# A change to a kernel

A Trainium2 kernel in raw Bass. Each change is traced through the code before it is run; then its result is given, and at the end why.

## The inputs

The reference program's inputs, by name, type and shape:

~~~text
x: float32 [2, 512, 128]
ctx_1024: float32 [2, 154, 128]
mask_BxSxS2_bk0: bool [2, 512, 154]
L0_xattn_Wq: float32 [128, 128]
L0_xattn_bq: float32 [128]
L0_xattn_Wk: float32 [128, 128]
L0_xattn_bk: float32 [128]
L0_xattn_Wv: float32 [128, 128]
L0_xattn_bv: float32 [128]
L0_xattn_Wo: float32 [128, 128]
L0_xattn_bo: float32 [128]
L0_ffn_gate_w: float32 [8, 128]
L0_ffn_ln_w: float32 [128]
L0_ffn_ln_b: float32 [128]
L0_ffn_fc1s: float32 [8, 512, 128]
L0_ffn_b1s: float32 [8, 512]
L0_ffn_fc2s: float32 [8, 128, 512]
L0_ffn_b2s: float32 [8, 128]
L1_xattn_W_attn: float32 [128, 256]
L1_ffn_Wr: float32 [128, 32]
L1_ffn_br: float32 [32]
L1_ffn_Wg_s: float32 [128, 64]
L1_ffn_bg_s: float32 [64]
L1_ffn_Wu_s: float32 [128, 64]
L1_ffn_bu_s: float32 [64]
L1_ffn_Wd_s: float32 [64, 128]
L1_ffn_bd_s: float32 [128]
L1_ffn_Wg: float32 [32, 128, 64]
L1_ffn_bg: float32 [32, 64]
L1_ffn_Wu: float32 [32, 128, 64]
L1_ffn_bu: float32 [32, 64]
L1_ffn_Wd: float32 [32, 64, 128]
L1_ffn_bd: float32 [32, 128]
~~~

## The kernel

This version passes the check below. Parts that the changes do not touch are left out, as marked.

~~~python
from contextlib import ExitStack
import numpy as np
import concourse.bass as bass
from concourse import mybir
P = 128
D = 128
B, S = 2, 512
T = B * S // P
TB = T // B
SK = 154
SH = SK // 2
HEADS, DH = 16, 8
# ... lines 13 to 18 left out
COMBOS = 2 * B
# ... lines 20 to 22 left out
QUADS = 2 * COMBOS
# ... lines 24 to 51 left out
VGROUPS = ((0, 4), (4, HBLK))
# ... lines 53 to 65 left out
def maxes(cc, part):
    return part + 1 if cc == 0 else 2 + PARTS * (cc - 1) + part + 1
# ... lines 68 to 76 left out
def build(nc, x_d, ctx2_d, mask_d, watt_d, pack_d, rows_d, gate_d, fc1_d, fc2_d, wout_d, wr_d, rec_d,
          bd_d, out_d):
    with ExitStack() as ctx:
# ... lines 80 to 96 left out
        bank = ctx.enter_context(nc.psum_tensor("bank", [P, 8, 512], F32))
# ... lines 98 to 159 left out
        osb = sb("osb", [P, S])
# ... lines 161 to 188 left out
        esel = osb[:, :].bitcast(BF16)
# ... lines 190 to 202 left out
        mT_psum mT_ready score_psum exp_done pv_done osb_ready aq_psum att_ready at_psum attT_ready proj_psum xbo_ready
        pad_zero ones_ready sm_filled x1_ready x1T_psum x1T_ready logit_psum lgsub_ready lgexp_ready sc_ready screp_ready srep_psum srep_ready
# ... lines 205 to 213 left out
        Z = {n: sem(n) for n in names}
# ... lines 215 to 257 left out
        def _(pool):
# ... lines 259 to 314 left out
            pool.wait_ge(Z["pv_done"], len(ROUNDS) * COMBOS)
# ... lines 316 to 343 left out
            for _ in ("x2", "x3"):
                rsqrt(shifts=True)
                rsqrt()
            for n in range(SPLITS, PAIRS):
                split(n)
        @block.vector
        def _(dve):
            chain = [0]
            def link(ins):
                chain[0] += 1
                ins.then_inc(Z["dve_chain"], 1)
                dve.wait_ge(Z["dve_chain"], chain[0])
            norms = [0]
            def measure(src, t0, twice=False):
                h = norms[0] % 2
                norms[0] += 1
                for i in range(TB):
                    ins = dve.bn_stats(stats[:, h, i, :], src[:, t0 + i, :])
                link(ins)
                return aggregate(norms[0], twice)
            def aggregate(n, twice=False):
                h = (n - 1) % 2
                for i in range(TB):
                    ins = dve.bn_aggr(mv[:, h, i, :], stats[:, h, i, :])
                link(ins)
                dve.tensor_scalar(negmean[:, h], mv[:, h, :, 0], -1.0, None, ALU.mult)
                dve.tensor_scalar_add(vareps[:, h], mv[:, h, :, 1], EPS).then_inc(Z["var_ready"], 1)
                if twice:
                    dve.tensor_scalar(vtwice[:, h], mv[:, h, :, 1], 1.0 + EPS, EPS * EPS, ALU.mult, ALU.add)\
                        .then_inc(Z["twice_var"], 1)
                return n
            def center(n, src, dst, t0, done):
                h = (n - 1) % 2
                dve.wait_ge(Z["rstd_ready"], n)
                for i in range(TB):
                    dve.tensor_scalar(dst[:, t0 + i, :], src[:, t0 + i, :], mv[:, h, i, 0:1], rstd[:, h, i:i + 1],
                                      ALU.subtract, ALU.mult).then_inc(Z[done], 1)
            def norm(src, dst, t0, done):
                center(measure(src, t0), src, dst, t0, done)
            dve.wait_ge(L["x0"], 16)
            norm(x, xn, 0, "xn_ready")
            dve.wait_ge(L["pack"], 16)
            def k_lo(g):
                dve.wait_ge(Z["khi_ready"], g + 1)
                low = kh[2 * QW:3 * QW, g, :, :].rearrange("p b k -> p (b k)")
                dve.scalar_tensor_tensor(low, keys_bank(g)[2 * QW:3 * QW, :], const("bk")[2 * QW:3 * QW, g:g + 1], f32(low),
                                         ALU.add, ALU.subtract).then_inc(Z["klo_ready"], 1)
            def q_lo(cc):
                dve.wait_ge(Z["qhi_ready"], cc + 1)
                low = qs[QW:2 * QW, cc % QSLOTS, :]
                dve.scalar_tensor_tensor(low, bank[QW:2 * QW, 6, :], const("bq")[QW:2 * QW, cc % 4:cc % 4 + 1], f32(low),
                                         ALU.add, ALU.subtract).then_inc(Z["qlo_ready"], 1)
            def maxima(cc, part):
                at = cc // 2 % 2 * TB
                dve.wait_ge(Z["rough_done"], maxes(cc, part))
                if cc == 0:
                    dst = smax[:, 2 * part:2 * part + 2, 0:HQ]
                    src = flat[:, 3 * 512 * part:3 * 512 * part + 2 * HALF].rearrange("p (t h k) -> p t h k", t=2, h=HQ)
                else:
                    pair, kind = divmod(part, 3)
                    at, h0 = at + 2 * pair, cc % 2 * QW
                    if kind < 2:
                        dst = smax[:, at + kind, h0:h0 + 3]
                        src = bank[:, kind, 0:3 * SK].rearrange("p (h k) -> p h k", h=3)
                    else:
                        dst = smax[:, at:at + 2, h0 + 3]
                        src = bank[:, 2, 0:2 * SK].rearrange("p (t k) -> p t k", t=2)
                dve.tensor_reduce(dst, src, AX.X, ALU.max).then_inc(Z["max_done"], 1)
            def normalise(c, part=None):
                g = c % 2
                dve.wait_ge(Z["aq_psum"], c + 1 + (part or 0))
# ... lines 415 to 421 stand in the diff
                dve.tensor_tensor(to, turned_[:, :, 0:2 * DH].rearrange("p n (h d) -> p n h d", h=2),
                                  rden[:, 4 * i0:4 * i1, :, None].broadcast_to([P, n, 2, DH]), ALU.mult)\
                    .then_inc(Z["att_ready"], 1)
            def residual(b, c0=0, c1=S):
                dve.wait_ge(Z["proj_psum"], b + 1 + (c0 > 0))
                dve.wait_ge(Z["xbo_ready"], 1)
                v = x1[:, b * TB:(b + 1) * TB, :].rearrange("p t d -> p (t d)")[:, c0:c1]
                dve.tensor_tensor(v, bank[:, 4 if c0 else 6 + b, c0:c1], v, ALU.add).then_inc(Z["x1_ready"], 1)
            k_lo(0)
            dve.wait_ge(Z["klo_ready"], 1)
            dve.wait_ge(Z["pad_zero"], 3)
            dve.tensor_tensor(*expansion(0)).then_inc(Z["k_first"], 1)
            k_lo(1)
            def logit_bank(b):
                return bank[:, (2, 6)[b], 0:TB * E0].rearrange("p (t e) -> p t e", t=TB)
            def gate_shift(b, n):
                ts, h = slice(b * TB, (b + 1) * TB), (n - 1) % 2
                link(dve.tensor_tensor(lg[:, ts], mv[:, h, :, 0, None].broadcast_to([P, TB, E0]),
                                       gsum[:, None, :].broadcast_to([P, TB, E0]), ALU.mult))
                dve.wait_ge(Z["logit_psum"], b + 1)
                link(dve.tensor_tensor(lg[:, ts], logit_bank(b), lg[:, ts], ALU.add))
                dve.wait_ge(Z["rstd_ready"], n)
                link(dve.tensor_tensor(lg[:, ts], lg[:, ts], rstd[:, h, :, None].broadcast_to([P, TB, E0]), ALU.mult))
                link(dve.tensor_reduce(small[:, 0, ts], lg[:, ts], AX.X, ALU.max))
                dve.tensor_tensor(lg[:, ts], lg[:, ts], small[:, 0, ts, None].broadcast_to([P, TB, E0]), ALU.subtract)\
                    .then_inc(Z["lgsub_ready"], 1)
            def gate_scores(b):
                ts = slice(b * TB, (b + 1) * TB)
                dve.wait_ge(Z["lgexp_ready"], b + 1)
                link(dve.tensor_reduce(small[:, 1, ts], lg[:, ts], AX.X, ALU.add))
                link(dve.reciprocal(small[:, 2, ts], small[:, 1, ts]))
                dve.tensor_tensor(sc[:, ts], lg[:, ts], small[:, 2, ts, None].broadcast_to([P, TB, E0]), ALU.mult)\
                    .then_inc(Z["sc_ready"], 1)
                dve.wait_ge(Z["sc_ready"], b + 1)
                dve.tensor_copy(screp[:, ts], sc[:, ts, :, None].broadcast_to([P, TB, E0, P // E0]))\
                    .then_inc(Z["screp_ready"], 1)
            q_lo(0)
            k_lo(2)
            maxima(0, 0)
            maxima(0, 1)
            k_lo(3)
            q_lo(1)
            dve.wait_ge(L["x1"], 16)
            second = measure(x, TB)
            maxima(1, 0)
            q_lo(2)
            maxima(1, 1)
            maxima(1, 2)
            maxima(1, 3)
            center(second, x, xn, TB, "xn_ready")
            maxima(1, 4)
            maxima(1, 5)
            maxima(2, 0)
            maxima(2, 1)
            maxima(2, 2)
            q_lo(3)
            maxima(2, 3)
            maxima(2, 4)
            maxima(2, 5)
            maxima(3, 0)
            maxima(3, 1)
            maxima(3, 2)
            q_lo(4)
            maxima(3, 3)
            maxima(3, 4)
            maxima(3, 5)
            maxima(4, 0)
            maxima(4, 1)
            q_lo(5)
            maxima(4, 2)
            maxima(4, 3)
            maxima(4, 4)
            maxima(4, 5)
            maxima(5, 0)
            maxima(5, 1)
            maxima(5, 2)
            maxima(5, 3)
            q_lo(6)
            maxima(5, 4)
            maxima(5, 5)
            maxima(6, 0)
            q_lo(7)
            maxima(6, 1)
            maxima(6, 2)
            normalise(0)
            maxima(6, 3)
            maxima(6, 4)
            maxima(6, 5)
            maxima(7, 0)
            maxima(7, 1)
            maxima(7, 2)
            maxima(7, 3)
            maxima(7, 4)
            normalise(1)
            maxima(7, 5)
            dve.wait_ge(L["mask"], 16)
            dve.tensor_scalar(keep[:, :, :], mask[:, :, :], 0.0, None, ALU.is_equal).then_inc(Z["keep_ready"], 1)
            dve.wait_ge(L["late"], 48)
            dve.tensor_copy(trib[:, :], const("tri")).then_inc(Z["consts_ready"], 1)
            dve.tensor_copy(groupb[:, :], const("group")).then_inc(Z["consts_ready"], 1)
            residual(0)
# ... lines 523 to 533 stand in the diff
                residual(1, a * S // 2, (a + 1) * S // 2)
                dve.wait_ge(Z["x1_ready"], 2 + a)
                for i in (2 * a, 2 * a + 1):
# ... lines 537 to 542 stand in the diff
            for k, shift in enumerate(SHIFTS):
                dve.tensor_scalar(junk[:, :], srep[:, :], const("cand0") if k == 0 else cand[:, :].bitcast(F32),
                                  0.0, ALU.is_ge, ALU.add, accum_out=count[:, :]).then_inc(Z["count_ready"], 1)
                dve.wait_ge(Z["count_ready"], k + 1)
                dve.tensor_scalar(okb[:, :], count[:, :], CAP - 0.5, None, ALU.is_ge).then_inc(Z["ok_ready"], 1)
                jg = const("jg")[:, k:k + 1] if k <= EXACT else None
                if 1 <= k < EXACT:
                    link(dve.tensor_scalar(base[:, :], cand[:, :], jg, None, ALU.add))
                elif k == EXACT:
                    dve.tensor_scalar(prefix[:, :], cand[:, :], jg, None, ALU.add).then_inc(Z["prefix_ready"], 1)
                dve.wait_ge(Z["nok_psum"], k + 1)
                nok = bank[:, 7, 0:1]
                if k < EXACT:
                    dve.tensor_scalar(cand[:, :], nok, float(1 << shift), base[:, :] if k else const("jf")[:, 0:1],
                                      ALU.mult, ALU.add).then_inc(Z["cand_ready"], 1)
                    dve.wait_ge(Z["cand_ready"], k + 1)
                    continue
                last = k + 1 == len(SHIFTS)
                if not last:
                    dve.tensor_scalar(delta[:, 0:1], nok, float(1 << shift), const("jf")[:, k:k + 1], ALU.mult, ALU.add)\
                        .then_inc(Z["delta_ready"], 1)
                dve.tensor_scalar(delta[:, 1:2], nok, -1.0, float(1 << shift), ALU.add, ALU.mult)\
                    .then_inc(Z["delta_ready"], 1)
                dve.wait_ge(Z["delta_ready"], 2 * (k - EXACT) + (1 if last else 2))
                dve.wait_ge(Z["prefix_ready"], k - EXACT + 1)
                if not last:
                    dve.tensor_tensor(cand[:, :], prefix[:, :], delta[:, 0:1], ALU.bitwise_or)\
                        .then_inc(Z["cand_ready"], 1)
                dve.tensor_tensor(prefix[:, :], prefix[:, :], delta[:, 1:2], ALU.bitwise_or)\
                    .then_inc(Z["prefix_ready"], 1)
                if not last:
                    dve.wait_ge(Z["cand_ready"], k + 1)
            dve.wait_ge(Z["thr_psum"], 1)
            link(dve.tensor_copy(thr[:, :], bank[:, 6, 0:P].rearrange("p (e j) -> p e j", e=E0)[:, :, 0]))
            tb = thr[:, None, :].broadcast_to([P, T, E0])
            dve.tensor_tensor(gteq[:, 0], sc[:, :, :], tb, ALU.is_gt).then_inc(Z["gteq_ready"], 1)
            dve.tensor_tensor(gteq[:, 1], sc[:, :, :], tb, ALU.is_equal).then_inc(Z["gteq_ready"], 1)
            dve.wait_ge(Z["pre_psum"], 2)
            upto = bank[:, 6, 0:T * E0].rearrange("p (t e) -> p t e", t=T)
            link(dve.scalar_tensor_tensor(work[:, 0], upto, float(CAP), gteq[:, 1], ALU.is_lt, ALU.mult))
            link(dve.tensor_tensor(work[:, 1], work[:, 0], gteq[:, 0], ALU.add))
            dve.wait_ge(Z["pre_ready"], 1)
            link(dve.scalar_tensor_tensor(work[:, 2], upto, float(CAP), pre[:, :, :], ALU.min, ALU.add))
            dve.scalar_tensor_tensor(slot[:, :, :], work[:, 2], -NOSLOT, work[:, 1], ALU.add, ALU.mult)\
                .then_inc(Z["slot_ready"], 1)
            dve.wait_ge(Z["slot_ready"], 1)
            def picks(g, t):
                n = E0 // 2
                dve.tensor_tensor(pick[:, t, g * n:(g + 1) * n, :], const("iota")[:, None, :].broadcast_to([P, n, P]),
                                  slot[:, t, g * n:(g + 1) * n, None].broadcast_to([P, n, P]), ALU.is_equal)\
                    .then_inc(Z["pick_ready"], 1)
            def picks_turned(e):
                for b in range(B):
                    if b and e >= 2:
                        low_out(e - 2)
                    dve.wait_ge(Z["slotb_psum"], 2 * e + b + 1)
                    dve.tensor_scalar(pickT[:, e, b * S:(b + 1) * S], bank[:, 5, :], const("row"), None, ALU.is_equal)\
                        .then_inc(Z["pickT_ready"], 1)
            def slot_scores(g):
                dve.wait_ge(Z["w_psum"], g + 1)
                n = E0 // 2
                dve.tensor_copy(wslot[:, g * n:(g + 1) * n], bank[:, 1, 0:n]).then_inc(Z["w_ready"], 1)
            def low_out(e):
                dve.wait_ge(Z["ohi_ready"], e + 1)
                dve.scalar_tensor_tensor(olo[:, e, :], bank[:, 4, 0:D], wslot[:, e:e + 1], f32(ohi[:, e, :]),
                                         ALU.mult, ALU.subtract).then_inc(Z["olo_ready"], 1)
            for t in range(T):
                picks(0, t)
            for e in range(E0):
                picks_turned(e)
                if e in (1, E0 // 2):
                    slot_scores(2 * e // E0)
# ... lines 615 to 726 left out
        def _(act):
# ... lines 728 to 746 left out
            def values(b, r):
                if b and r == 0:
                    act.wait_ge(Z["vaug_ready"], 4 * b)
                i0, i1 = VGROUPS[r]
                act.wait_ge(Z["v_psum"], 2 * b + r + 1)
                act.copy(vraw[:, i0:i1, :].rearrange("p i d -> p (i d)"), bank[:, 6, 0:(i1 - i0) * P])\
# ... lines 753 to 761 left out
            def outputs(c, c0=0, c1=S):
# ... lines 763 to 765 left out
                act.copy(osb[:, c0:c1], bank[:, 5, c0:c1]).then_inc(Z["osb_ready"], 1)
# ... lines 767 to 770 left out
            def gate_input(b):
                act.wait_ge(Z["x1T_psum"], b + 1)
                act.copy(xnT[:, b * S:(b + 1) * S], bank[:, b, :]).then_inc(Z["x1T_ready"], 1)
            def gate_exp(b):
                act.wait_ge(Z["lgsub_ready"], b + 1)
                v = lg[:, b * TB:(b + 1) * TB, :]
                act.activation(v, v, ACT.Exp).then_inc(Z["lgexp_ready"], 1)
# ... lines 778 to 789 left out
                act.wait_ge(Z["score_psum"], n + 1)
                if n >= RING:
                    cm, im = divmod(n - RING, NBLK)
                    act.wait_ge(Z["pv_done"], len(ROUNDS) * cm + ROUND_OF[ORDER[cm][im]] + 1)
                act.activation(pT[:, n % RING, :], bank[:, 3 + n % 2, :], ACT.Exp, scale=float(DH) ** -0.5)\
                    .then_inc(Z["exp_done"], 1)
            keys(3)
            queries(1)
            act.wait_ge(L["late"], 48)
            indicators(act.copy, 0)
            minus_max(0)
            queries(2)
            exponents(0, 0)
            exponents(0, 1)
            values(0, 0)
            exponents(0, 2)
            values(0, 1)
            exponents(0, 3)
            turned(1)
            exponents(0, 4)
            minus_max(1)
            queries(3)
            exponents(0, 5)
            exponents(0, 6)
            exponents(0, 7)
            queries(4)
            exponents(0, 8)
            queries(5)
            exponents(0, 9)
            minus_max(2)
            minus_max(3)
            exponents(1, 0)
            exponents(1, 1)
            exponents(1, 2)
            exponents(1, 3)
            exponents(1, 4)
            outputs(0)
            queries(6)
            exponents(1, 5)
            exponents(1, 6)
            exponents(1, 7)
            exponents(1, 8)
            minus_max(4)
            minus_max(5)
            queries(7)
            exponents(1, 9)
            exponents(2, 0)
            exponents(2, 1)
            exponents(2, 2)
            values(1, 0)
            outputs(1)
            exponents(2, 3)
            exponents(2, 4)
            values(1, 1)
            exponents(2, 5)
            exponents(2, 6)
            exponents(2, 7)
            exponents(2, 8)
            minus_max(6)
            minus_max(7)
            exponents(2, 9)
            exponents(3, 0)
            with_bias(0)
            exponents(3, 1)
            exponents(3, 2)
            exponents(3, 3)
            outputs(2)
            exponents(3, 4)
            exponents(3, 5)
            exponents(3, 6)
            exponents(3, 7)
# ... lines 861 to 873 stand in the diff
                act.wait_ge(Z["twice_ready"], 2 * b + 2)
                act.wait_ge(Z["x1_ready"], 1 + 2 * b)
                center(x1, xn, b * TB, b, "yh_ready", rtwice, shtwice)
            act.wait_ge(Z["cw_psum"], 1)
            act.copy(cwa[:, :, :].rearrange("p b d -> p (b d)"), bank[0:SH, 0, 0:B * D])
            act.copy(cwb[:, :, :].rearrange("p b d -> p (b d)"), bank[0:SH, 0, B * D:2 * B * D])\
                .then_inc(Z["cw_ready"], 1)
            act.wait_ge(Z["yh_ready"], T)
            act.copy(yhi[:, :, :], xn[:, :, :]).then_inc(Z["yhi_ready"], 1)
            act.wait_ge(Z["sc_ready"], 2)
            act.copy(schl[:, :, 0:E0], sc[:, :, :]).then_inc(Z["schi_ready"], 1)
            act.copy(esel[:, :].rearrange("p (e j) -> p e j", e=E0), ident[:, 0:E0, None].broadcast_to([P, E0, P]))\
                .then_inc(Z["esel_ready"], 1)
            for b in range(B):
                act.wait_ge(Z["shift_ready"], 2 * b + 2)
                center(x1, res, b * TB, b, "res_ready", rplus, shift)
            act.wait_ge(Z["warm_done"], 1)
            act.activation(warm[:, :], neghalf[:, 0:1], ACT.Gelu_apprx_tanh).then_inc(Z["warm_done"], 1)
            act.wait_ge(Z["pre_psum"], 1)
            act.copy(pre[:, :, :].rearrange("p t e -> p (t e)"), bank[:, 7, 0:T * E0]).then_inc(Z["pre_ready"], 1)
            for b in range(B):
                act.wait_ge(Z["slotT_psum"], b + 1)
                if b == 0:
                    act.wait_ge(Z["cleared"], 2)
                act.copy(slotT[0:E0, b * S:(b + 1) * S], bank[0:E0, 6 + b, :]).then_inc(Z["slotT_ready"], 1)
            def gathered(g):
                act.wait_ge(Z["gath_psum"], g + 1)
                for c0, c1 in ((0, P), (P, S)):
                    act.activation(ygT[:, g * S + c0:g * S + c1], bank[:, 0, c0:c1], ACT.Identity, bias=const("ln_b"),
                                   scale=const("ln_w")).then_inc(Z["ygT_ready"], 1)
            def gathered_scores(g):
                cs = slice(g * S, (g + 1) * S)
                act.wait_ge(Z["wrow_psum"], g + 1)
                act.copy(wrow[:, cs], bank[0:2 * E0, 1, :]).then_inc(Z["wrow_ready"], 1)
            def high_out(e):
                act.wait_ge(Z["fc2_psum"], e + 1)
                act.wait_ge(Z["w_ready"], 1 + 2 * e // E0)
                act.activation(ohi[:, e, :], bank[:, 4, 0:D], ACT.Copy, scale=wslot[:, e:e + 1])\
                    .then_inc(Z["ohi_ready"], 1)
            gathered(0)
            for e in range(E0):
                if e >= 2:
                    high_out(e - 2)
                act.wait_ge(Z["fc1_psum"], e + 1)
                for f in range(FT):
                    act.activation(hid[:, e % 2, f, :], bank[:, 2 + e % 2, f * P:(f + 1) * P], ACT.Gelu_apprx_tanh,
                                   bias=b1[:, e, f:f + 1]).then_inc(Z["hid_ready"], 1)
                if e == 0:
                    gathered_scores(0)
                if e == 3:
                    gathered(1)
                    gathered_scores(1)
            high_out(E0 - 2)
            high_out(E0 - 1)
            for b in range(B):
                act.wait_ge(Z["scat_psum"], b + 1)
                act.copy(xnT[:, b * S:(b + 1) * S], bank[:, 6 + b, :]).then_inc(Z["scT_ready"], 1)
            act.wait_ge(Z["shift_ready"], 5)
            center(x2, xn, 0, 0, "y2a_ready")
            for b in range(B):
                act.wait_ge(Z["y2T_psum"], b + 1)
                act.copy(xnT[:, b * S:(b + 1) * S], bank[:, 6 + b, :]).then_inc(Z["y2T_ready"], 1)
            def exponents(b, i0, i1):
                act.wait_ge(Z["negmax_ready"], b + 1)
                for t in range(b * TB + i0, b * TB + i1):
                    act.activation(sm[:, t, :], sm[:, t, :], ACT.Exp, bias=negmax[:, t:t + 1],
                                   accum_out=ssum[:, t:t + 1]).then_inc(Z["p1_ready"], 1)
            def turned_exponents(b):
                act.wait_ge(Z["p1T_psum"], b + 1)
                act.copy(pTa[:, b, :], bank[0:SH, b, :]).then_inc(Z["p1T_ready"], 1)
                act.copy(pTb[:, b, :], bank[0:SH, 3 + 2 * b, :]).then_inc(Z["p1T_ready"], 1)
# ... lines 945 to 999 left out
        def _(pe):
            def turn(dst, src, n=P):
                return pe.transpose(dst, src, ident[0:n, 0:n])
            def idle_work(n, to):
                moving = pack[:, PACK["tri"][0]:PACK["group"][1]].bitcast(BF16)
                for _ in range(n):
                    pe.matmul(bank[:, to, :], onesb[:, :], moving, start=True, stop=True)
# ... lines 1007 to 1015 left out
            def early_work(n, to):
                for _ in range(n):
                    pe.matmul(bank[:, to, :], onesb[:, :], onesb[:, None, :].broadcast_to([P, 4, P]), start=True, stop=True)
            pe.wait_ge(Z["consts_ready"], 3)
            early_work(14, 7)
# ... lines 1021 to 1030 left out
            def turned(b):
                take6(Z["xnT_ready"], b + 1)
                pe.wait_ge(Z["xn_ready"], TB * (b + 1))
                for i in range(TB):
                    ins = turn(bank[:, 6, i * P:(i + 1) * P], xn[:, b * TB + i, :])
# ... lines 1036 to 1044 left out
            def values(b, r):
# ... lines 1046 to 1048 left out
                i0, i1 = VGROUPS[r]
                for i in range(i0, i1):
                    o = (P * i) % SK
                    ins = pe.matmul(bank[:, 6, (i - i0) * D:(i - i0 + 1) * D], ctx2[:, b, o:o + P], wv,
                                    start=True, stop=True)
                ins.then_inc(Z["v_psum"], 1)
            def rough(cc, part):
                def one(to, t, k0, k1):
                    return pe.matmul(to, qs[0:3 * QW, cc % QSLOTS, t * P:(t + 1) * P], ks[0:3 * QW, cc, k0:k1],
                                     start=True, stop=True)
                if part == 0:
                    pe.wait_ge(Z["qlo_ready"], cc + 1)
                    pe.wait_ge(*((Z["expanded"], cc) if cc else (Z["k_first"], 1)))
                if cc == 0:
                    if part:
                        pe.wait_ge(Z["klo_ready"], 2)
                        pe.wait_ge(Z["gsum_ready"], 1)
                    for t, parts in ((0, ((0, 512), (512, HALF))), (1, ((HALF, 1024), (1024, 2 * HALF)))):
                        for k0, k1 in parts:
                            ins = one(flat[:, 3 * 512 * part + k0:3 * 512 * part + k1], 2 * part + t,
                                      k0 - t * HALF, k1 - t * HALF)
                else:
                    before = maxes(cc, part - 3) if part > 2 else maxes(cc - 1, part + 3) if cc > 1 else maxes(0, 1)
                    pe.wait_ge(Z["max_done"], before)
                    pair, kind = divmod(part, 3)
                    if kind < 2:
                        ins = one(bank[:, kind, 0:3 * SK], 2 * pair + kind, 0, 3 * SK)
                    else:
                        for t in range(2):
                            ins = one(bank[:, 2, t * SK:(t + 1) * SK], 2 * pair + t, 3 * SK, HALF)
                ins.then_inc(Z["rough_done"], 1)
            def maxima(cc, both=False):
                take7(Z["mT_ready"], cc + 1 + both)
                pe.wait_ge(Z["max_done"], maxes(cc + both, PARTS - 1 if cc else 1))
                q0, q1 = (0, QW + HQ) if both else (cc % 2 * QW, cc % 2 * QW + HQ)
                for i in range(TB):
                    ins = turn(bank[0:q1 - q0, 7, i * P:(i + 1) * P], smax[:, cc // 2 % 2 * TB + i, q0:q1])
                ins.then_inc(Z["mT_psum"], 1)
            def scores(c, i):
                n = c * NBLK + i
                q, j = divmod(ORDER[c][i], HBLK)
                cc = 2 * c + q
                if n >= 2:
                    pe.wait_ge(Z["exp_done"], n - 1)
                if all(blk // HBLK != q for blk in ORDER[c][:i]):
                    pe.wait_ge(Z["mT_ready"], cc + 1)
                    pe.wait_ge(Z["qlo_ready"], cc + 1)
                    pe.wait_ge(*((Z["expanded"], cc) if cc else (Z["k_first"], 1)))
                pe.matmul(bank[:, 3 + n % 2, :], ks[0:KQ, cc, j * P:(j + 1) * P], qs[0:KQ, cc % QSLOTS, :],
                          start=True, stop=True).then_inc(Z["score_psum"], 1)
            def attend(c, r):
                b, g = c // 2, c % 2
                if r == 0:
                    pe.wait_ge(Z["vaug_ready"], 4 * (b + 1))
                    pe.wait_ge(Z["ones_ready"], b + 1)
                    if c:
                        pe.wait_ge(Z["osb_ready"], c)
                pe.wait_ge(Z["exp_done"], c * NBLK + max(ORDER[c].index(blk) for _, _, blk in ROUNDS[r]) + 1)
                for j, s, blk in ROUNDS[r]:
                    at = ORDER[c].index(blk)
                    ins = pe.matmul(bank[32 * j:32 * j + 32, 5, :], vaug[:, b, g, 3 * j + s, :],
                                    pT[:, (c * NBLK + at) % RING, :], start=(r == 0), stop=(r == len(ROUNDS) - 1))
                ins.then_inc(Z["pv_done"], 1)
            def out_turned(c):
                take7(Z["att_ready"], c + 1)
                pe.wait_ge(Z["osb_ready"], c + 1)
                for i in range(TB):
                    ins = turn(bank[:, 7, i * P:(i + 1) * P], osb[:, i * P:(i + 1) * P])
                ins.then_inc(Z["aq_psum"], 1)
            def back_turned(b):
                take6(Z["attT_ready"], b + 1)
                pe.wait_ge(Z["att_ready"], 2 * (b + 1))
                for i in range(TB):
                    ins = turn(bank[:, 6, i * P:(i + 1) * P], att[:, i * P:(i + 1) * P])
                ins.then_inc(Z["at_psum"], 1)
# ... lines 1124 to 1134 stand in the diff
                for i in (2 * part, 2 * part + 1):
                    ins = turn(bank[:, part, i * P:(i + 1) * P], att[:, i * P:(i + 1) * P])
                ins.then_inc(Z["at_psum"], 1)
            def project(b):
                if b == 0:
                    take6(Z["x1_ready"], 1)
                else:
                    pe.wait_ge(Z["mT_ready"], QUADS)
                    pe.wait_ge(Z["att_ready"], COMBOS - 1)
                for i in range(TB):
                    half = b and i >= TB // 2
                    pe.wait_ge(Z["attT_ready"], b + 1 + half)
                    ins = pe.matmul(bank[:, 4 if half else 6 + b, i * P:(i + 1) * P], attT[:, i * P:(i + 1) * P],
                                    wo, start=True, stop=True)
                    if i == TB - 1 or (b and i == TB // 2 - 1):
                        ins.then_inc(Z["proj_psum"], 1)
            def gate_turn(b):
                for i in range(TB):
                    pe.wait_ge(Z["x1_ready"], 1 if b == 0 else 2 + 2 * i // TB)
                    ins = turn(bank[:, b, i * P:(i + 1) * P], x1[:, b * TB + i, :])
                ins.then_inc(Z["x1T_psum"], 1)
            def logits(b):
                pe.wait_ge(L["gate"], 16)
                pe.wait_ge(Z["x1T_ready"], b + 1)
                for i in range(TB):
                    t = b * TB + i
                    ins = pe.matmul(bank[:, (2, 6)[b], i * E0:(i + 1) * E0], xnT[:, t * P:(t + 1) * P], gate[:, :],
                                    start=True, stop=True)
                ins.then_inc(Z["logit_psum"], 1)
            def score_rows(b):
                pe.wait_ge(Z["screp_ready"], b + 1)
                for i in range(TB):
                    ins = turn(bank[:, 3 + b, i * P:(i + 1) * P], screp[:, b * TB + i].rearrange("p e j -> p (e j)"))
                ins.then_inc(Z["srep_psum"], 1)
            turned(0)
            early_work(2, 7)
            queries(0)
            keys(2)
            pe.wait_ge(L["gate"], 16)
            pe.matmul(bank[:, 5, 0:E0], neghalf[:, 0:1].broadcast_to([P, P]), gate[:, :], start=True, stop=True)\
                .then_inc(Z["gsum_psum"], 1)
            early_work(4, 0)
            rough(0, 0)
            keys(3)
            rough(0, 1)
            queries(1)
            pe.wait_ge(Z["max_done"], 1)
            early_work(4, 0)
            maxima(0)
            queries(2)
            rough(1, 0)
            rough(1, 1)
            scores(0, 0)
            rough(1, 2)
            rough(1, 3)
            scores(0, 1)
            scores(0, 2)
            values(0, 0)
            rough(1, 4)
            rough(1, 5)
            scores(0, 3)
            values(0, 1)
            rough(2, 0)
            scores(0, 4)
            turned(1)
            rough(2, 1)
            maxima(1)
            queries(3)
            rough(2, 2)
            scores(0, 5)
            rough(2, 3)
# ... lines 1206 to 1227 left out
            scores(1, 0)
            scores(1, 1)
            attend(0, 2)
            scores(1, 2)
            rough(4, 5)
            scores(1, 3)
            rough(5, 0)
            rough(5, 1)
            scores(1, 4)
            queries(6)
            scores(1, 5)
            rough(5, 2)
            scores(1, 6)
            rough(5, 3)
            rough(5, 4)
            attend(1, 0)
            scores(1, 7)
            scores(1, 8)
            rough(5, 5)
            queries(7)
            maxima(4, both=True)
            attend(1, 1)
            rough(6, 0)
            rough(6, 1)
            scores(1, 9)
            rough(6, 2)
            scores(2, 0)
            out_turned(0)
            rough(6, 3)
            scores(2, 1)
            scores(2, 2)
            rough(6, 4)
            values(1, 0)
            rough(6, 5)
            attend(1, 2)
            rough(7, 0)
            scores(2, 3)
            scores(2, 4)
            rough(7, 1)
            values(1, 1)
            rough(7, 2)
            scores(2, 5)
            rough(7, 3)
            rough(7, 4)
            scores(2, 6)
            out_turned(1)
            scores(2, 7)
            rough(7, 5)
            scores(2, 8)
            attend(2, 0)
            maxima(6, both=True)
            scores(2, 9)
            attend(2, 1)
            scores(3, 0)
            back_turned(0)
            scores(3, 1)
            scores(3, 2)
            attend(2, 2)
            scores(3, 3)
            project(0)
            scores(3, 4)
            scores(3, 5)
            attend(3, 0)
            scores(3, 6)
            out_turned(2)
            scores(3, 7)
            scores(3, 8)
            gate_turn(0)
            scores(3, 9)
            attend(3, 1)
            attend(3, 2)
            logits(0)
# ... lines 1300 to 1311 stand in the diff
            pe.wait_ge(L["wout"], 16)
            for b in range(B):
                pe.matmul(bank[0:SH, 0, b * D:(b + 1) * D], ctx2[:, b, 0:SH], wout[:, 0, :], start=True, stop=True)
                ins = pe.matmul(bank[0:SH, 0, (B + b) * D:(B + b + 1) * D], ctx2[:, b, SH:SK], wout[:, 0, :],
                                start=True, stop=True)
            ins.then_inc(Z["cw_psum"], 1)
            pe.wait_ge(Z["consts_ready"], 6)
            pe.wait_ge(Z["x1_ready"], 3)
            for k in range(len(SHIFTS)):
                pe.wait_ge(Z["ok_ready"], k + 1)
                if 1 <= k <= EXACT:
                    pe.wait_ge(Z["cand_ready"], k)
                elif k:
                    pe.wait_ge(Z["delta_ready"], 2 * (k - EXACT))
                pe.matmul(bank[:, 7, 0:1], groupb[:, :], okb[:, :], start=True, stop=True).then_inc(Z["nok_psum"], 1)
                if k + 1 < len(SHIFTS):
                    idle_work(5, 5)
            pe.wait_ge(Z["prefix_ready"], len(SHIFTS) - EXACT + 1)
            turn(bank[:, 6, 0:P], prefix[:, :].bitcast(F32).broadcast_to([P, P])).then_inc(Z["thr_psum"], 1)
            pe.wait_ge(Z["gteq_ready"], 2)
            upto = bank[:, 6, 0:T * E0].rearrange("p (t e) -> p t e", t=T)
            less = bank[:, 7, 0:T * E0].rearrange("p (t e) -> p t e", t=T)
            pe.matmul(bank[:, 7, 0:T * E0], trib[:, :], gteq[:, 0].rearrange("p t e -> p (t e)"), start=True, stop=False)
            for t in range(T):
                ins = pe.matmul(less[:, 0:t + 1, :], minusb[:, :], gteq[:, 0, t, None, :].broadcast_to([P, t + 1, E0]),
                                start=False, stop=(t == T - 1))
            ins.then_inc(Z["pre_psum"], 1)
            pe.matmul(bank[:, 6, 0:T * E0], trib[:, :], gteq[:, 1].rearrange("p t e -> p (t e)"), start=True, stop=False)
            for t in range(T - 1):
                n = T - 1 - t
                pe.matmul(upto[:, t + 1:, :], onesb[:, :], gteq[:, 1, t, None, :].broadcast_to([P, n, E0]),
                          start=False, stop=False)
            for t in range(T):
                ins = pe.matmul(upto, onesb[:, :], gteq[:, 0, t, None, :].broadcast_to([P, T, E0]),
                                start=False, stop=(t == T - 1))
            ins.then_inc(Z["pre_psum"], 1)
            idle_work(6, 5)
            pe.wait_ge(L["fc1"], 16)
            pe.wait_ge(L["fc2"], 16)
            pe.wait_ge(L["rows"], 16)
            pe.wait_ge(Z["slot_ready"], 1)
            for b in range(B):
                for i in range(TB):
                    ins = turn(bank[0:E0, 6 + b, i * P:(i + 1) * P], slot[:, b * TB + i, :])
                ins.then_inc(Z["slotT_psum"], 1)
            pe.wait_ge(Z["ylo_ready"], 1)
            pe.wait_ge(Z["sclo_ready"], 1)
            def gather(g, t0, t1):
                n = E0 // 2
                if g and t0 == 0 and t1:
                    pe.wait_ge(Z["ygT_ready"], 2 * g)
                for t in range(t0, t1):
                    pe.wait_ge(Z["pick_ready"], T * g + t + 1)
                    to = pick[:, t, g * n:(g + 1) * n, :].rearrange("p e s -> p (e s)")
                    pe.matmul(bank[:, 0, :], yhi[:, t, :], to, start=(t == 0), stop=False)
                    ins = pe.matmul(bank[:, 0, :], ylo[:, t, :], to, start=False, stop=(t == T - 1))
                    if t == T - 1:
                        ins.then_inc(Z["gath_psum"], 1)
            def gather_scores(g):
                n = E0 // 2
                if g:
                    pe.wait_ge(Z["w_ready"], g)
                for t in range(T):
                    ins = pe.matmul(bank[0:2 * E0, 1, :], schl[:, t, :],
                                    pick[:, t, g * n:(g + 1) * n, :].rearrange("p e s -> p (e s)"),
                                    start=(t == 0), stop=(t == T - 1))
                ins.then_inc(Z["wrow_psum"], 1)
            def slot_scores(g):
                n = E0 // 2
                pe.wait_ge(Z["wrow_ready"], g + 1)
                for j in range(n):
# ... lines 1383 to 1436 left out
            for b in range(B):
                pe.wait_ge(Z["scT_ready"], b + 1)
                for i in range(TB):
                    ins = turn(bank[:, b, i * P:(i + 1) * P], xnT[:, (b * TB + i) * P:(b * TB + i + 1) * P])
                ins.then_inc(Z["back_psum"], 1)
            idle_work(12, 5)
            pe.wait_ge(L["wr"], 16)
            tile = lambda b, i: slice((b * TB + i) * P, (b * TB + i + 1) * P)
            def inputs_turned(b):
                for i in range(TB):
                    pe.wait_ge(Z["y2_ready" if b else "y2a_ready"], i + 1)
                    ins = turn(bank[:, 6 + b, i * P:(i + 1) * P], xn[:, b * TB + i, :])
# ... lines 1449 to 1460 left out
            def exponents_turned(b):
                for i in range(TB):
                    pe.wait_ge(Z["p1_ready"], TB * b + i + 1)
                    turn(bank[0:SH, b, i * P:(i + 1) * P], sm[:, b * TB + i, 0:SH])
                    ins = turn(bank[0:SH, 3 + 2 * b, i * P:(i + 1) * P], sm[:, b * TB + i, SH:SK])
# ... lines 1466 to 1473 left out
            def ffn_input_turned(b):
                for i in range(TB):
                    pe.wait_ge(Z["y3_ready" if b else "y3a_ready"], i + 1)
                    ins = turn(bank[:, 6 + b, i * P:(i + 1) * P], y0[:, b * TB + i, :])
# ... lines 1478 to 1487 left out
            def router_turned(b):
                pe.wait_ge(Z["wsel_ready"], b + 1)
                for i in range(TB):
                    ins = turn(bank[0:E1, (4, 7)[b], i * P:(i + 1) * P], wsel[:, b * TB + i, :])
# ... lines 1492 to 1535 left out
            def result_turned(b):
                pe.wait_ge(Z["yT_ready"], b + 1)
                for i in range(TB):
                    c = (b * TB + i) * P
                    ins = turn(bank[:, 6 + b, i * P:(i + 1) * P], yT[:, c:c + P])
# ... lines 1541 to 1552 left out
            idle_work(4, 5)
# ... lines 1554 to 1663 left out
~~~

## The check

Each version is built for the chip and then run in the instruction-level simulator with its race detector on. The run must end, and the outputs must be finite and agree with the reference within bounds. A version can fail by a data race, a semaphore race, a deadlock, NaN or inf, wrong values, a read of memory that it has not written, or a refusal by the build. The simulator fills memory that was never written with NaN and refuses most reads of bytes that still belong to an earlier tile.

## Change 1, to the kernel above

~~~diff
--- before.py
+++ after.py
@@ -415,7 +415,7 @@
                 if c == 2:
                     dve.wait_ge(Z["at_psum"], 1)
                 i0, i1 = (0, TB) if part is None else (2 * part, 2 * part + 2)
-                turned_ = bank[:, 7 if part is None else (6, 2)[part], i0 * P:i1 * P].rearrange("p (n c) -> p n c", c=32)
+                turned_ = bank[:, 7 if part is None else (6, 3)[part], i0 * P:i1 * P].rearrange("p (n c) -> p n c", c=32)
                 to = att[:, i0 * P:i1 * P].rearrange("p (n g h d) -> p n g h d", g=2, h=2, d=DH)[:, :, g]
                 n = 4 * (i1 - i0)
                 link(dve.reciprocal(rden[:, 4 * i0:4 * i1, :], turned_[:, :, 2 * DH:2 * DH + 2]))
@@ -523,11 +523,11 @@
             dve.wait_ge(Z["x1_ready"], 1)
             n = measure(x1, 0, twice=True)
             normalise(2)
+            dve.wait_ge(Z["att_ready"], COMBOS - 1)
+            for part in range(2):
+                normalise(COMBOS - 1, part)
             dve.wait_ge(Z["gsum_ready"], 1)
             gate_shift(0, n)
-            for part in range(2):
-                normalise(COMBOS - 1, part)
-            gate_scores(0)
             norms[0] += 1
             n = norms[0]
             for a in range(2):
@@ -537,6 +537,7 @@
                     ins = dve.bn_stats(stats[:, (n - 1) % 2, i, :], x1[:, TB + i, :])
             link(ins)
             aggregate(n, twice=True)
+            gate_scores(0)
             gate_shift(1, n)
             gate_scores(1)
             dve.wait_ge(Z["srep_ready"], 2)
@@ -861,13 +862,13 @@
             exponents(3, 8)
             exponents(3, 9)
             gate_input(0)
-            gate_exp(0)
             for c0, c1 in ((0, S // 2), (S // 2, S)):
                 outputs(COMBOS - 1, c0, c1)
             for c0, c1 in ((0, S // 2), (S // 2, S)):
                 with_bias(1, c0, c1)
+            gate_exp(0)
+            gate_input(1)
             gate_rows(0)
-            gate_input(1)
             gate_exp(1)
             gate_rows(1)
             for b in range(B):
@@ -1124,11 +1125,9 @@
             def last_out_turned(part):
                 if part == 0:
                     take6(Z["att_ready"], COMBOS)
-                else:
-                    pe.wait_ge(Z["lgsub_ready"], 1)
                 pe.wait_ge(Z["osb_ready"], COMBOS + part)
                 for i in (2 * part, 2 * part + 1):
-                    ins = turn(bank[:, 2 if part else 6, i * P:(i + 1) * P], osb[:, i * P:(i + 1) * P])
+                    ins = turn(bank[:, 3 if part else 6, i * P:(i + 1) * P], osb[:, i * P:(i + 1) * P])
                 ins.then_inc(Z["aq_psum"], 1)
             def last_back_turned(part):
                 pe.wait_ge(Z["att_ready"], COMBOS + part)
@@ -1300,12 +1299,15 @@
             pe.wait_ge(Z["consts_ready"], 6)
             for part in range(2):
                 last_out_turned(part)
+            pe.wait_ge(Z["att_ready"], COMBOS - 1)
+            early_work(2, 7)
             for part in range(2):
                 last_back_turned(part)
+            early_work(2, 7)
             project(1)
+            early_work(3, 7)
+            gate_turn(1)
             score_rows(0)
-            gate_turn(1)
-            idle_work(3, 5)
             logits(1)
             idle_work(9, 5)
             score_rows(1)
~~~

### Trace

1. Hunks, in the diff's order.
   - `normalise`, last combo: part 1 reads bank 3 instead of 2.
   - DVE: the two `normalise(3, part)` calls move ahead of `gate_shift(0, n)`, behind a new `att_ready` >= 3 wait. `gate_scores(0)` moves after the second `aggregate`.
   - ACT: `gate_exp(0)` moves after `with_bias(1)`, and `gate_input(1)` goes ahead of `gate_rows(0)`.
   - PE `last_out_turned`: the `lgsub_ready` wait is dropped, and part 1 writes bank 3.
   - PE tail: a wait `att_ready` >= 3 and `early_work(2, 7)` are added, then `early_work(2, 7)` before `project(1)` and `early_work(3, 7)` after it. `gate_turn(1)` moves before `score_rows(0)`, and `idle_work(3, 5)` goes.

2. Does bank 3 still hold scores when `last_out_turned(1)` writes it? `scores` uses `3 + n % 2`, with n = 0..39, so the last user of bank 3 is n = 38, read by ACT's `exponents(3, 8)`. The `attend(3, r)` calls wait for `exp_done` up to the highest position in each round. The rounds span the ten blocks, so 40 is waited for. The write is then ordered after the read. The dropped `lgsub_ready` wait protected the DVE read of `logit_bank(0)`, which is bank 2; that bank is no longer written here. Closed.

3. Next writer of bank 3: `score_rows(0)` (`3 + b`, b = 0). `normalise(3, 1)` reads bank 3 and raises `att_ready` to 5. `last_back_turned(1)` waits for `COMBOS + part` = 5 earlier on PE. Closed.

4. DVE same-engine hazard: `normalise(3, 0)` rewrites `rden[:, 0:8]`, which `normalise(2)`'s multiply reads. The multiply is the third `att_ready` increment, and the new `dve.wait_ge(Z["att_ready"], COMBOS - 1)` waits for 3. Part 1 uses `rden[:, 8:16]`, which is disjoint. Closed.

5. Is there a cycle of waits? `normalise(3, 0)` needs `aq_psum` 4, from `last_out_turned(0)`, which needs `osb_ready` 4 from ACT's `outputs(3, ...)`. That now comes before `gate_exp(0)`, so no `lgsub_ready` is needed.
   - `with_bias(1)` comes next; its body is left out, but `project(1)` needs `attT_ready` 2 and 3.
   - `gate_exp(0)` needs `lgsub_ready` 1 from `gate_shift(0)`, which follows `normalise(3, 1)`.
   - `gate_input(1)` needs `gate_turn(1)`, which needs `x1_ready` 2, 2, 3, 3 for i = 0..3, from the `residual(1, ...)` calls. Those precede `gate_scores(0)` on DVE.
   - `score_rows(0)` needs `screp_ready` 1, whose `lgexp_ready` 1 is already given. `logits(1)` and `gate_shift(1)` follow.

   No cycle shows in the printed lines.

6. Banks 0 and 1 for `last_back_turned`: bank 0 was read by `gate_input(0)`, and `logits(0)` waited for `x1T_ready` 1. Bank 1 was read by `maxima(7, 4)`, and PE's `maxima(6, both=True)` waits for `maxes(7, 5)`. Closed.

7. First new `early_work(2, 7)`: it writes all 512 columns of bank 7. The last reader is `normalise(2)` (`7 if part is None`), and the new PE wait `att_ready` >= 3 covers it. The moving operand is `onesb`, guarded by the opening `consts_ready` wait. Closed. The second `early_work(2, 7)` follows with only PE writes to bank 7 in between. Closed.

8. `early_work(3, 7)` after `project(1)`: what does bank 7 hold then? In `project`, `bank[:, 4 if half else 6 + b, ...]` with b = 1 gives bank 7 for i = 0, 1 (columns 0..255) and bank 4 for i = 2, 3. At i = 1, `proj_psum` becomes 2; at i = 3 it becomes 3.
   The consumer is `residual(1, 0, 256)`: `dve.wait_ge(Z["proj_psum"], b + 1 + (c0 > 0))` = 2, then it reads `bank[:, 4 if c0 else 6 + b, c0:c1]` = bank 7, columns 0..255, and raises `x1_ready` to 2.

9. Does PE wait for that read? Between i = 1 and `early_work(3, 7)` the only wait is `attT_ready` 3, which is ACT's and not DVE's. `early_work` has no wait inside: `pe.matmul(bank[:, to, :], onesb[:, :], ..., start=True, stop=True)`. The first wait on `x1_ready` 2 is in `gate_turn(1)`, which now comes after it.
   Can `attT_ready` 3 imply the read through another chain? It comes from the second half of the back-turned data, which depends on `att_ready` 5, set before `residual(1)` in DVE order. So no. The old filler, `idle_work(3, 5)`, wrote bank 5 and came after `gate_turn(1)`.

10. So PE writes bank 7 over columns that DVE reads, with nothing ordering them. The Trainium skill's PSUM page says two engines in one bank and quadrant at once collide, and that hardware does not arbitrate. If PE wins, x1 would also take the ones product (128.0), giving wrong values, but the unordered pair is present on every schedule.

11. Rest of the tail: `gate_turn(1)` writes bank 1 after `attT_ready` 3 was waited for. `logits(1)` writes bank 6, whose part-0 reader is covered by `att_ready` 4. No second fault.

12. Forecast: the race detector reports the bank 7 write by `early_work(3, 7)` against `residual(1, 0, 256)`. Wrong values would only be the consequence.

Verdict before the run: it fails with a data race (chance of passing: 3 in 100).

### Result

The version failed with a data race.

~~~text
PsumBankConflict: PSUM bank conflict (core 0): DVE READ(bank) and the earlier PE WRITE(bank) both use PSUM bank 7, partitions 0-31, and nothing orders them: the earlier instruction is PE instruction #274 and engine DVE is only synchronized with PE instructions through #269.
Prior Instruction I-2216 :  PE Matmult out=[dt.float32@bank_set+3584:[[4096, 128], [1, 512]]] in=[dt.bfloat16@onesb_set:[[128, 128], [0, 4], [1, 128]], dt.bfloat16@onesb_set:[[128, 128], [1, 128]]] start_tensor_calc=True stop_tensor_calc=True tile_size=(128, 128) tile_position=(0, 0) 
Current Instruction I-501 : DVE TensorTensor wait:S[xbo_ready]>=1 out=[dt.float32@x1_set+512:[[1024, 128], [1, 256]]] in=[dt.float32@bank_set+3584:[[4096, 128], [1, 256]], dt.float32@x1_set+512:[[1024, 128], [1, 256]]] op=AluOpType.add  update:S[x1_ready]++1
~~~

## Trying a fix

Steps 8 to 10 found this fault. I-2216, PE #274, is a Matmult over 512 columns at offset 3584, bank 7, and fits the last of `early_work(3, 7)`. I-501 is `residual(1, 0, 256)` reading columns 0 to 255. DVE is synchronized with PE only through #269. The filler needs a bank with no pending reader.

~~~diff
--- before.py
+++ after.py
@@ -1306,5 +1306,5 @@
             early_work(2, 7)
             project(1)
-            early_work(3, 7)
+            early_work(3, 5)
             gate_turn(1)
             score_rows(0)
~~~

Bank 5 was last read by the two `outputs(COMBOS - 1, ...)` copies, and `last_out_turned(1)` already waited for `osb_ready` 5, so no reader is pending. The later `idle_work(9, 5)` overwrites the filler. Bank 7 then keeps the projection for `residual(1, 0, 256)`. No wait or count changes, so no new cycle arises. The remaining risk is a left-out reader of bank 5, or a fault among the moved gate calls that this one hid. Chance of passing: 90 in 100.

The patched version passed the check.

The run confirms that moving the three fillers to bank 5 removes the reported conflict and that the other moves pass together; the patched version was not run on a chip. The patch cures the fault, adds no wait and gives up only the filler's bank. Placing `early_work(3, 7)` after `gate_turn(1)` would also order it, behind `x1_ready` >= 2, but the filler would then come later. No hunk was tested alone.

## Why change 1 failed

The rule is the message's: one bank and the same partitions, two engines, no order. In the first passing kernel the filler after `project(1)` was `idle_work(3, 5)`, in bank 5 and after `gate_turn(1)`, so bank 7 was left alone.

On a chip the result could be wrong (not run): the Trainium skill's PSUM page says colliding reads mostly get wrong data. Apart from that, a filler write that lands before the read replaces the projection, since it has `start=True`.

The trace in hindsight. Steps 8 and 9 decided it.

Step 7 is loose in "with only PE writes to bank 7 in between", though its conclusion holds: no write to bank 7 lies between the two `early_work(2, 7)` calls, since `last_back_turned` writes `bank[:, part]`, banks 0 and 1.

Step 2's "The rounds span the ten blocks" rests on left-out `ROUNDS`; the `osb_ready` >= 5 wait closes that doubt, because `outputs` for the last combo follows `exponents(3, 8)` on ACT. Steps 5, 9 and 11 lean on the left-out code around `attT_ready`. The patched version keeps every other move, so for the simulator it settles the doubts about cycles and about banks 0, 1, 3 and 6.

To carry over. When filler matmuls are added or moved on PE, find the last access by another engine to the bank they overwrite, and a PE wait before the filler that orders it behind that access, directly or through a chain of other waits. A bank that a projection has just written is still owed to its DVE reader.
